# A change to a kernel

A Trainium2 kernel in Tile for eight cores. Each change is traced through the code before it is run; then its result is given, and at the end why.

## The inputs

From the reference program:

~~~python
kernel_name = 'mk_conv_preact_d2_conv_nchw256_746050'
~~~

The reference program's inputs, by name, type and shape, before any split over the cores:

~~~text
x: bfloat16 [8, 256, 128, 128]
L0_conv_Wp: bfloat16 [512, 256]
L0_conv_bp: bfloat16 [512]
L0_conv_Wm: bfloat16 [256, 256]
L0_conv_bm: bfloat16 [256]
L0_conv_alpha: bfloat16 [1]
L0_conv_beta: bfloat16 [1]
L1_conv_w1: bfloat16 [16, 256]
L1_conv_w2: bfloat16 [256, 16]
~~~

## The kernel

This version passes the check below. Parts that the changes do not touch are left out, as marked.

~~~python
import numpy as np
from concourse import mybir
import concourse.bass as bass
from concourse.libnrt import get_dma_mask_from_physical, PhysicalAddress, logical_to_physical_core_id
BF = mybir.dt.bfloat16
F32 = mybir.dt.float32
ACTF = mybir.ActivationFunctionType
ALU = mybir.AluOpType
# ... lines 9 to 15 stand in the diff
def _route(arm, rank):
    dst = logical_to_physical_core_id(arm.logical - arm.logical % 8 + rank, 0, trn_type="TRN2")
    pa = PhysicalAddress.from_phys(dst, node_id=arm.node_id_4)
    return pa, get_dma_mask_from_physical(arm.pa.phys, dst)
def _send(cc, arm, targets, src, sem):
    dsts = []
    for rank, ap in targets:
        pa, mask = _route(arm, rank)
        dsts.append(bass.Dst(ap, rid=pa.rid, pnc=pa.pnc, write_sem=sem.sem if hasattr(sem, "sem") else sem))
    cc.remote_dma_fused([bass.RemoteDMATransfer(dma_engine_mask=mask, src=src, dsts=dsts)])
def kernel(tc, ins, outs):
# ... lines 27 to 32 left out
    V, A, P, G = nc.vector, nc.scalar, nc.tensor, nc.gpsimd
    groups = [list(range(8))]
    pid = nc.sync.partition_id()
    is0 = nc.sync.snap(pid == 0)
    with ExitStack() as es:
        def pool(name, bufs):
            return es.enter_context(tc.sbuf_pool(name=name, bufs=bufs))
        def ppool(name, bufs):
# ... lines 41 to 48 stand in the diff
        oh_p = pool("oh", 5)
        land_p = pool("land", 3)
        w = pool("w", 2)
        u = pool("u", 1)
        sm = pool("sm", 2)
        ps_sim = ppool("ps_sim", 2)
        ps_bt = ppool("ps_bt", 2)
        ps_mm = ppool("ps_mm", 2)
# ... lines 57 to 59 left out
        eyeb_np = np.eye(128, dtype=np.float32)
        grp_np = np.kron(np.eye(16), np.ones((8, 8))).astype(np.float32)
        b32_np = np.kron(np.eye(4), np.ones((32, 32))).astype(np.float32)
        cmask_np = np.zeros((128, 2, 2), np.float32)
        for pch in range(128):
            cmask_np[pch, (pch // 32) // 2, (pch // 32) % 2] = 1
        par_np = np.zeros((128, 4), np.float32)
# ... lines 67 to 69 left out
        ex_np = np.zeros((128, 128), np.float32)
        ex_np[0:16] = grp_np[0:128:8]
        cst = np.concatenate([eyeb_np, grp_np, b32_np, cmask_np.reshape(128, 4), par_np, ex_np], axis=1)
        cst_sb = const.tile([128, 520], F32, name="cst_sb")
        nc.sync.dma_start(out=cst_sb[:], in_=nc.inline_tensor(cst, name="cst_all")[:, :])
        idf = cst_sb[:, 0:128]
        grp = cst_sb[:, 128:256]
        cmask = cst_sb[:, 384:388].rearrange("p (a b) -> p a b", a=2)
        exp16 = cst_sb[0:16, 392:520]
        par = cst_sb[:, 388:392]
        idb = const.tile([128, 128], BF, name="idb")
# ... lines 81 to 89 stand in the diff
        wmst = stg[:, 1, 0:512].rearrange("p (g c) -> p g c", g=2)
        nc.scalar.dma_start(out=wmst, in_=Wm.rearrange("(g p) c -> p g c", p=128))
        w1st = stg[0:16, 2, 0:256]
        nc.scalar.dma_start(out=w1st, in_=w1[:, :])
        w2st = stg[:, 3, 0:32].rearrange("p (g c) -> p g c", g=2)
        nc.scalar.dma_start(out=w2st, in_=w2.rearrange("(g p) c -> p g c", p=128))
        bst = const.tile([128, 2], BF, name="bst")
        nc.scalar.dma_start(out=bst[:], in_=bm.rearrange("(g p) -> p g", p=128))
        bpp_st = const.tile([128, 2], BF, name="bpp_st")
# ... lines 99 to 102 left out
        nc.scalar.dma_start(out=bpv_st, in_=bp.rearrange("(o d) -> o d", o=1).to_broadcast([128, 512]))
        ab_st = const.tile([128, 2], BF, name="ab_st")
        nc.scalar.dma_start(out=ab_st[:, 0:1], in_=alpha.rearrange("(o f) -> o f", o=1).to_broadcast([128, 1]))
        nc.scalar.dma_start(out=ab_st[:, 1:2], in_=beta.rearrange("(o f) -> o f", o=1).to_broadcast([128, 1]))
        bmc = const.tile([128, 2], F32, name="bmc")
        V.tensor_copy(out=bmc[:], in_=bst[:])
        bpp = const.tile([128, 2], F32, name="bpp")
        V.tensor_copy(out=bpp[:], in_=bpp_st[:])
        bpv = const.tile([128, 4, 32], F32, name="bpv")
        bpv5 = bpv_st.rearrange("p (g f t j) -> p g f t j", g=4, f=2, t=2)
        V.tensor_scalar(out=bpv[:], in0=bpv5[:, :, 0, 1, :], scalar1=par[:, 0:1], scalar2=None, op0=ALU.mult)
        V.scalar_tensor_tensor(out=bpv[:], in0=bpv5[:, :, 1, 1, :], scalar=par[:, 1:2], in1=bpv[:], op0=ALU.mult, op1=ALU.add)
        abf = const.tile([128, 2], F32, name="abf")
        V.tensor_copy(out=abf[:], in_=ab_st[:])
        WpT = const.tile([128, 2, 2, 8, 32], BF, name="WpT")
        for g in range(4):
            pt = ps_bt.tile([128, 4, 128], BF, name="bt_ps")
            for a in range(2):
                P.transpose(pt[:, a, :], wst[:, g, 128 * a:128 * a + 128], idb[:])
# ... lines 122 to 125 left out
        WmT = const.tile([128, 2, 256], BF, name="WmT")
        for a in range(2):
            pt = ps_bt.tile([128, 4, 128], BF, name="bt_ps")
            for g in range(2):
                P.transpose(pt[:, g, :], wmst[:, g, 128 * a:128 * a + 128], idb[:])
            V.tensor_copy(out=WmT[:, a, :], in_=pt[:, 0:2, :].rearrange("p g d -> p (g d)"))
        w1T = const.tile([128, 2, 16], F32, name="w1T")
        w2T = const.tile([16, 2, 128], F32, name="w2T")
        pt = ps_bt.tile([128, 4, 128], BF, name="bt_ps")
        for a in range(2):
            P.transpose(pt[:, a, 0:16], w1st[:, 128 * a:128 * a + 128], idb[0:16, 0:16])
            P.transpose(pt[0:16, 2 + a, :], w2st[:, a, :], idb[:])
        V.tensor_copy(out=w1T[:], in_=pt[:, 0:2, 0:16])
# ... lines 139 to 145 stand in the diff
        V.memset(lnk[:], 10 * float(np.log(2.0)))
        S = {}
        NPIX = 1.0 / (8 * 128 * 128)
        def group_stats(mean, src4, r_):
            V.tensor_scalar(out=mean, in0=src4[:, 0:2], scalar1=NPIX, scalar2=None, op0=ALU.mult)
            t2 = sm.tile([128, 2], F32, name="gs_t2")
            V.scalar_tensor_tensor(out=t2[:], in0=mean, scalar=-1.0, in1=mean, op0=ALU.mult, op1=ALU.mult)
            V.scalar_tensor_tensor(out=t2[:], in0=src4[:, 2:4], scalar=NPIX, in1=t2[:], op0=ALU.mult, op1=ALU.add)
            V.tensor_scalar(out=t2[:], in0=t2[:], scalar1=0.0, scalar2=1e-5, op0=ALU.max, op1=ALU.add)
            A.activation(t2[:], t2[:], ACTF.Ln)
            A.activation(r_, t2[:], ACTF.Exp, scale=-0.5)
        ev = {}
        def at(slot, phase, fn, *args):
# ... lines 159 to 207 stand in the diff
            for R in range(8):
# ... lines 209 to 219 stand in the diff
            P.matmul(pss[:, 0:4], lhsT=exp16, rhs=d["s4g"][:], start=True, stop=True)
            s4 = sm.tile([128, 4], F32, name="s4")
            V.tensor_copy(out=s4[:], in_=pss[:, 0:4])
            mean = sm.tile([128, 2], F32, name="mean1")
            rr = d["rr"] = sm.tile([128, 2], F32, name="rr1")
            group_stats(mean[:], s4[:], rr[:])
            mm = d["mm"] = sm.tile([128, 2, 2], BF, name="mm")
            V.tensor_copy(out=mm[:, 0, :], in_=mean[:])
            V.tensor_tensor(out=mm[:, 1, :], in0=mean[:], in1=mm[:, 0, :], op=ALU.subtract)
        def r3(n):
            d = S[n]
            Ws = d["Ws"] = w.tile([128, 2, 512], BF, name="Ws")
            for a in range(2):
                V.tensor_scalar(out=Ws[:, a, :], in0=WpT[:, a].rearrange("p t f j -> p (t f j)"), scalar1=d["rr"][:, a:a + 1], scalar2=None, op0=ALU.mult)
        def r4(n):
            d = S[n]
            Ws, mm, pb = d["Ws"], d["mm"], d["pb"]
            psb = ps_s.tile([128, 512], F32, name="small")
            for g in range(2):
                for a in range(2):
                    P.matmul(psb[:, 2 * g:2 * g + 2], lhsT=Ws[:, a, 128 * g:128 * g + 128], rhs=mm[:, :, a], start=(a == 0 and g == 0), stop=(a == 1), skip_group_check=True)
            for h in range(2):
                for a in range(2):
                    P.matmul(psb[:, 256:512], lhsT=mm[:, h, a:a + 1].to_broadcast([128, 128]), rhs=Ws[:, a, 256:512], start=False, stop=(h == 1 and a == 1), skip_group_check=True)
            bpc = d["bpc"] = sm.tile([128, 2], F32, name="bpc")
            pb2 = psb[:, 0:4].rearrange("p (g h) -> p g h", g=2)
            V.tensor_tensor(out=bpc[:], in0=bpp[:], in1=pb2[:, :, 0], op=ALU.subtract)
            V.tensor_tensor(out=bpc[:], in0=bpc[:], in1=pb2[:, :, 1], op=ALU.subtract)
            bsel = d["bsel"] = w.tile([128, 4, 32], F32, name="bsel")
            pv = psb[:, 256:512].rearrange("p (g f j) -> p g f j", g=4, f=2)
            V.scalar_tensor_tensor(out=bsel[:], in0=pv[:, :, 0, :], scalar=par[:, 2:3], in1=bpv[:], op0=ALU.mult, op1=ALU.add)
            V.scalar_tensor_tensor(out=bsel[:], in0=pv[:, :, 1, :], scalar=par[:, 3:4], in1=bsel[:], op0=ALU.mult, op1=ALU.add)
        def r5(n):
            d = S[n]
            Ws, bpc, pb = d["Ws"], d["bpc"], d["pb"]
# ... lines 255 to 318 stand in the diff
                    P.matmul(psq[:, 8 * q + 4 * g:8 * q + 4 * g + 4], lhsT=ysq[:, g, 128 * q:128 * q + 128], rhs=b32[:, 0:128:32], start=(q == 0 and g == 0), stop=True, skip_group_check=True)
            inv = d["inv", b] = sm.tile([128, 32], F32, name="inv")
            V.tensor_scalar(out=inv[:], in0=psq[:, 0:32], scalar1=1e-24, scalar2=float(2.0 ** 20), op0=ALU.max, op1=ALU.mult)
            A.activation(inv[:], inv[:], ACTF.Ln)
# ... lines 323 to 332 stand in the diff
            pq = d.pop(("sim", t))
            if t % 4 == 0:
                d["mx", t // 4] = sm.tile([128, 32], F32, name="mx")
            if t % 2 == 0:
                d["oh", t // 2] = oh_p.tile([128, 2, 512], BF, name="oh")
            mx, oh = d["mx", t // 4], d["oh", t // 2]
            j = 8 * (t % 4)
            V.tensor_reduce(out=mx[:, j:j + 8].rearrange("p (g f) -> p g f", f=2), in_=pq[:].rearrange("p (g s f) -> p g f s", g=4, f=2), axis=AX.X, op=ALU.max)
            mxb = mx[:, j:j + 8].rearrange("p (g o f) -> p g o f", g=4, o=1).to_broadcast([128, 4, 64, 2])
# ... lines 342 to 354 stand in the diff
            d = S[n]
            z = d["z", b] = sm.tile([128, 32], F32, name="z")
            V.tensor_tensor(out=z[:], in0=d.pop(("mx", b))[:], in1=d.pop(("inv", b))[:], op=ALU.mult)
            V.tensor_scalar(out=z[:], in0=z[:], scalar1=abf[:, 1:2], scalar2=-80.0, op0=ALU.add, op1=ALU.max)
            A.activation(z[:], z[:], ACTF.Exp, scale=-1.0)
        def z2(n, b):
            d = S[n]
            z = d.pop(("z", b))
            mv = d["mv", b] = sm.tile([128, 32], BF, name="mv")
            V.tensor_scalar(out=z[:], in0=z[:], scalar1=1.0, scalar2=None, op0=ALU.add)
            with nc.allow_low_precision("bf16 weights"):
                V.reciprocal(out=mv[:], in_=z[:])
        def mul(n, pr):
            d = S[n]
            mv = d["mv", pr // 2]
            t2 = pr % 2
            E_ = G if pr in POOLMUL else V
            mvb = mv[:, 16 * t2:16 * t2 + 16].rearrange("p (g o f) -> p g o f", g=8, o=1).to_broadcast([128, 8, 64, 2])
            ov = d["oh", pr][:].rearrange("p t (g s f) -> p (t g) s f", g=4, f=2)
# ... lines 374 to 381 stand in the diff
            if t % 4 == 0:
                d["BT", t // 4] = bt_p.tile([128, 4, 512], BF, name="BT")
            pag, pbt, oh, yv = d["pag"], d["pbt"], d["oh", pr], d["yv", pr]
# ... lines 385 to 493 stand in the diff
            for R in range(8):
                P.matmul(pss[:, 0:6], lhsT=d["every2"][:, R, :], rhs=idf[0:6, 0:6], start=(R == 0), stop=(R == 7))
            s6 = d["s6"] = sm.tile([128, 6], F32, name="s6")
            V.tensor_copy(out=s6[:], in_=pss[:, 0:6])
        def f2(n):
            d = S[n]
            s6 = d["s6"]
            psg = ps_s.tile([128, 512], F32, name="small")
            P.matmul(psg[:, 0:4], lhsT=grp, rhs=s6[:, 0:4], start=True, stop=True)
            mean = d["mean2"] = sm.tile([128, 2], F32, name="mean2")
            rr = d["rr2"] = sm.tile([128, 2], F32, name="rr2")
            group_stats(mean[:], psg, rr[:])
        def f3(n):
            d = S[n]
            s6, mean, rr = d["s6"], d["mean2"], d["rr2"]
            yc = sm.tile([128, 2], F32, name="yc")
            V.scalar_tensor_tensor(out=yc[:], in0=s6[:, 4:6], scalar=1.0 / 128, in1=mean[:], op0=ALU.mult, op1=ALU.subtract)
            V.tensor_tensor(out=yc[:], in0=yc[:], in1=rr[:], op=ALU.mult)
            psh = ps_s.tile([128, 512], F32, name="small")
            for a in range(2):
                P.matmul(psh[0:16, 0:1], lhsT=w1T[:, a, :], rhs=yc[:, a:a + 1], start=(a == 0), stop=(a == 1))
            h = d["h"] = sm.tile([16, 1], F32, name="h")
            V.tensor_scalar(out=h[:], in0=psh[0:16, 0:1], scalar1=0.0, scalar2=None, op0=ALU.max)
        def f4(n):
            d = S[n]
            psz = ps_s.tile([128, 512], F32, name="small")
            for a in range(2):
                P.matmul(psz[:, a:a + 1], lhsT=w2T[:, a, :], rhs=d["h"][:], start=(a == 0), stop=True, skip_group_check=True)
            sg = d["sg"] = sm.tile([128, 2], F32, name="sg")
            V.tensor_scalar(out=sg[:], in0=psz[:, 0:2], scalar1=-1.0, scalar2=80.0, op0=ALU.mult, op1=ALU.min)
            A.activation(sg[:], sg[:], ACTF.Exp)
        def f5(n):
            d = S[n]
            xt, sg, rr, mean = d["xt"], d["sg"], d["rr2"], d["mean2"]
            V.tensor_scalar(out=sg[:], in0=sg[:], scalar1=1.0, scalar2=None, op0=ALU.add)
            V.reciprocal(out=sg[:], in_=sg[:])
            V.tensor_tensor(out=sg[:], in0=sg[:], in1=rr[:], op=ALU.mult)
            Ac = sm.tile([128, 2], F32, name="Ac")
# ... lines 532 to 582 stand in the diff
                at(T + t - 1, 1, sim, n, t)
                at(T + t, 2, maxeq, n, t)
                at(T + 5 + t, 6, scat, n, t)
            for pr in range(8):
                at(T + 2 * pr + 2, 5, yval, n, pr)
                at(T + 4 * (pr // 2) + 4 + pr % 2, 5, mul, n, pr)
# ... lines 589 to 611 stand in the diff
                    fn(*args)
~~~

## The check

Each version is built for the chip and then run in the instruction-level simulator with its race detector on. The run must end, and the outputs must be finite and agree with the reference within bounds. A version can fail by a data race, a semaphore race, a deadlock, NaN or inf, wrong values, a read of memory that it has not written, or a refusal by the build. The simulator fills memory that was never written with NaN and refuses most reads of bytes that still belong to an earlier tile. Tile gives a tile its slot at its first write; tiles of one tag take their slots in the order in which the code first writes them, while other ready work may be reordered; a deadlock over slots is found when the kernel is built.

## Change 1, to the kernel above

~~~diff
--- before.py
+++ after.py
@@ -9,7 +9,7 @@
 AX = mybir.AxisListType
 NARM = 128
 def input_shard_spec():
-    return {"x": (None, None, ("core_a", "core_b", "hbm"), None)}
+    return {"x": (None, None, ("core_a", "core_b"), "hbm")}
 def _phys(arm, rank):
     tgt = arm.logical - arm.logical % 8 + rank
     return logical_to_physical_core_id(tgt, 0 if NARM == 128 else arm.logical // 128, trn_type="TRN2")
@@ -41,8 +41,8 @@
             return es.enter_context(tc.psum_pool(name=name, bufs=bufs))
         const = pool("const", 1)
         xp = pool("xp", 5)
+        ro_p = pool("ro", 2)
         yp_p = pool("yp", 2)
-        xf_p = pool("xf", 3)
         sq_p = pool("sq", 2)
         bt_p = pool("bt", 7)
         yv_p = pool("yv", 5)
@@ -81,9 +81,15 @@
         V.tensor_copy(out=idb[:], in_=idf)
         b32 = const.tile([128, 128], BF, name="b32")
         V.tensor_copy(out=b32[:], in_=cst_sb[:, 256:384])
-        dm = const.tile([128, 8], F32, name="dm")
-        eye8 = nc.inline_tensor(np.eye(8, dtype=np.float32), name="eye8")
-        nc.sync.dma_start(out=dm[:], in_=eye8[bass.ds(pid, 1), :].to_broadcast([128, 8]))
+        dm = const.tile([128, 2], F32, name="dm")
+        dg_np = np.zeros((8, 2), np.float32)
+        for r in range(8):
+            if r % 2 == r // 4:
+                dg_np[r, (r // 2) % 2] = 1
+        dgt = nc.inline_tensor(dg_np, name="dgt")
+        nc.sync.dma_start(out=dm[:], in_=dgt[bass.ds(pid, 1), :].to_broadcast([128, 2]))
+        pv_ = nc.vector.partition_id()
+        hb = nc.vector.snap(pv_ % 2)
         stg = land_p.tile([128, 7, 1024], BF, name="land")
         wst = stg[:, 0, 0:1024].rearrange("p (g c) -> p g c", g=4)
         nc.scalar.dma_start(out=wst, in_=Wp.rearrange("(g p) c -> p g c", p=128))
@@ -139,7 +145,7 @@
         V.tensor_copy(out=w2T[:], in_=pt[0:16, 2:4, :])
         Tbds = []
         for i in range(2):
-            tb = const.tile([128, 2, 4, 2, 32], BF, name=f"tbd{i}")
+            tb = const.tile([128, 4, 2, 32], BF, name=f"tbd{i}")
             G.memset(tb[:], 0.0)
             Tbds.append(tb)
         lnk = const.tile([128, 1], F32, name="lnk")
@@ -159,49 +165,37 @@
             ev.setdefault((slot, phase), []).append((fn, args))
         def load(n):
             d = S[n] = {}
-            xt = d["xt"] = xp.tile([128, 2, 2048], BF, name="xt")
-            for a in range(2):
-                nc.sync.dma_start(out=xt[:, a, :], in_=x[n, 128 * a:128 * a + 128].rearrange("p h w -> p (h w)"))
+            xt = d["xt"] = xp.tile([128, 2, 2, 1024], BF, name="xt")
+            for a in range(2):
+                nc.sync.dma_start(out=xt[:, :, a, :], in_=x[n, 128 * a:128 * a + 128].rearrange("p (k h) w -> p k (h w)", k=2))
+        def px(n, a, b, ln=512):
+            o = b * ln
+            return S[n]["xt"][:, o // 1024, a, o % 1024:o % 1024 + ln]
         def p_pool(n, a):
             d = S[n]
             xt = d["xt"]
             if a == 0:
                 d["own"] = w.tile([128, 64], F32, name="own")
                 d["st1"] = sm.tile([128, 4], F32, name="st1")
-            t1 = d["t1", a] = sq_p.tile([128, 2, 512], F32, name="v1a", tag="sq")
-            xa = xt[:, a, :].rearrange("p (h f) -> p h f", h=2)
-            G.tensor_tensor(out=t1[:], in0=xa[:, :, 0:512], in1=xa[:, :, 512:1024], op=ALU.add)
-            G.tensor_tensor(out=t1[:, :, 0:256], in0=t1[:, :, 0:256], in1=t1[:, :, 256:512], op=ALU.add)
+            t1 = d["t1", a] = sq_p.tile([128, 4, 256], F32, name="v1a", tag="sq")
+            for k in range(2):
+                xa = xt[:, k, a, :].rearrange("p (h f) -> p h f", h=2)
+                G.tensor_tensor(out=t1[:, 2 * k:2 * k + 2], in0=xa[:, :, 0:256], in1=xa[:, :, 256:512], op=ALU.add)
             G.tensor_tensor(out=t1[:, :, 0:128], in0=t1[:, :, 0:128], in1=t1[:, :, 128:256], op=ALU.add)
-            A.activation(junk[:], xt[:, a, :], ACTF.Square, accum_out=d["st1"][:, 2 + a:3 + a])
+            G.tensor_tensor(out=t1[:, :, 0:64], in0=t1[:, :, 0:64], in1=t1[:, :, 64:128], op=ALU.add)
+            A.activation(junk[:].rearrange("p (k f) -> p k f", k=2), xt[:, :, a, :], ACTF.Square, accum_out=d["st1"][:, 2 + a:3 + a])
         def p_red(n, a):
             d = S[n]
-            V.tensor_reduce(out=d["own"][:, 32 * a:32 * a + 32].rearrange("p (g b) -> p g b", g=2),
-                            in_=d.pop(("t1", a))[:, :, 0:128].rearrange("p g (b e) -> p g b e", e=8), axis=AX.X, op=ALU.add)
+            V.tensor_reduce(out=d["own"][:, 32 * a:32 * a + 32].rearrange("p (g b) -> p g b", g=4),
+                            in_=d.pop(("t1", a))[:, :, 0:64].rearrange("p g (b e) -> p g b e", e=8), axis=AX.X, op=ALU.add)
         def p_stat(n):
             d = S[n]
             own, st = d["own"], d["st1"]
             V.tensor_reduce(out=st[:, 0:2], in_=own[:].rearrange("p (a b) -> p a b", a=2), axis=AX.X, op=ALU.add)
             pss = ps_s.tile([128, 512], F32, name="small")
             P.matmul(pss[0:4, 0:16], lhsT=st[:], rhs=grp[:, 0:128:8], start=True, stop=True)
-            pay = sm.tile([4, 16], F32, name="pay1")
+            pay = d["pay1"] = sm.tile([4, 16], F32, name="pay1")
             V.tensor_copy(out=pay[:], in_=pss[0:4, 0:16])
-            every = d["every"] = u.tile([4, 8, 16], F32, name="every1")
-            pl = d["pl"] = u.tile([128, 4, 64], F32, name="pl")
-            with tc.collective(replica_groups=groups, shared_outs=[every[:], pl[:]], sems=2, stream="e1") as cc:
-                inc = cc.remote_dma_broadcast_einops(every[:], pay[:], remote_sem=cc.sems[0], repeat="R p f -> S p R f")
-                cc.wait_inc(cc.sems[0], inc, acquire=[every[:]])
-                for arm in tc.SwitchCoreId([mybir.EngineType.Pool], n=NARM):
-                    r = arm.logical % 8
-                    m = r % 4
-                    G.tensor_copy(out=pl[:, m, :], in_=own[:])
-                    _send(cc, arm, [(r ^ k, pl[:, m, :]) for k in range(1, 4)], own[:], cc.sems[1])
-                cc.wait_inc(cc.sems[1], 48, acquire=[pl[:]])
-        def xf_copy(n, fw):
-            d = S[n]
-            xf = d["xf", fw] = xf_p.tile([128, 2, 1024], BF, name="xf")
-            for a in range(2):
-                G.tensor_copy(out=xf[:, a, :].rearrange("p (r c) -> p r c", r=16), in_=d["xt"][:, a, :].rearrange("p (r w c) -> p w r c", r=16, w=2)[:, fw])
         def r1(n):
             d = S[n]
             pss = ps_s.tile([128, 512], F32, name="small")
@@ -209,11 +203,8 @@
                 P.matmul(pss[0:16, 0:4], lhsT=d["every"][:, R, :], rhs=idf[0:4, 0:4], start=(R == 0), stop=(R == 7))
             s4g = d["s4g"] = sm.tile([16, 4], F32, name="s4g")
             V.tensor_copy(out=s4g[:], in_=pss[0:16, 0:4])
-            pb = d["pb"] = u.tile([128, 2, 2, 64], BF, name="pb")
-            pl5 = d["pl"][:].rearrange("p m (a h f b) -> p a f m h b", a=2, h=2, f=2)
-            for a in range(2):
-                for f in range(2):
-                    V.tensor_scalar(out=pb[:, a, f, :].rearrange("p (m h b) -> p m h b", m=4, h=2), in0=pl5[:, a, f], scalar1=1.0 / 64, scalar2=None, op0=ALU.mult)
+            pb = d["pb"] = u.tile([128, 2, 64], BF, name="pb")
+            V.tensor_scalar(out=pb[:].rearrange("p a (m s) -> p a m s", m=2), in0=d["pl"][:].rearrange("p m (a s) -> p a m s", a=2), scalar1=1.0 / 64, scalar2=None, op0=ALU.mult)
         def r2(n):
             d = S[n]
             pss = ps_s.tile([128, 512], F32, name="small")
@@ -255,64 +246,60 @@
             psc = ps_s.tile([128, 512], F32, name="small")
             for g in range(2):
                 for a in range(2):
-                    P.matmul(psc[:, 128 * g:128 * g + 128], lhsT=Ws[:, a, 128 * g:128 * g + 128], rhs=pb[:, a].rearrange("p f s -> p (f s)"),
+                    P.matmul(psc[:, 64 * g:64 * g + 64], lhsT=Ws[:, a, 128 * g:128 * g + 128], rhs=pb[:, a],
                              start=(a == 0 and g == 0), stop=(a == 1), skip_group_check=True)
-            cp = d["cp"] = u.tile([128, 256], F32, name="cp")
-            csq = d["csq"] = u.tile([128, 256], BF, name="csq")
+            cp = d["cp"] = u.tile([128, 128], F32, name="cp")
+            csq = d["csq"] = u.tile([128, 128], BF, name="csq")
             for g in range(2):
-                A.activation(cp[:, 128 * g:128 * g + 128], psc[:, 128 * g:128 * g + 128], ACTF.Identity, bias=bpc[:, g:g + 1])
-                A.activation(csq[:, 128 * g:128 * g + 128], psc[:, 128 * g:128 * g + 128], ACTF.Square, bias=bpc[:, g:g + 1])
-            pbd = d["pbd"] = u.tile([128, 4, 64, 2], BF, name="pbd")
-            G.tensor_copy(out=pbd[:], in_=pb[:].rearrange("p a f (s o) -> p (a f) s o", o=1).to_broadcast([128, 4, 64, 2]))
+                A.activation(cp[:, 64 * g:64 * g + 64], psc[:, 64 * g:64 * g + 64], ACTF.Identity, bias=bpc[:, g:g + 1])
+                A.activation(csq[:, 64 * g:64 * g + 64], psc[:, 64 * g:64 * g + 64], ACTF.Square, bias=bpc[:, g:g + 1])
+            pbd = d["pbd"] = u.tile([128, 2, 64, 2], BF, name="pbd")
+            G.tensor_copy(out=pbd[:], in_=pb[:].rearrange("p a (s o) -> p a s o", o=1).to_broadcast([128, 2, 64, 2]))
         def r6(n):
             d = S[n]
             psn = ps_s.tile([128, 512], F32, name="small")
-            P.matmul(psn[:, 0:256], lhsT=b32[:], rhs=d["csq"][:], start=True, stop=True)
-            cn = d["cn"] = u.tile([128, 256], F32, name="cn")
-            V.tensor_scalar(out=cn[:], in0=psn[:, 0:256], scalar1=1e-24, scalar2=float(2.0 ** 20), op0=ALU.max, op1=ALU.mult)
+            P.matmul(psn[:, 0:128], lhsT=b32[:], rhs=d["csq"][:], start=True, stop=True)
+            cn = d["cn"] = u.tile([128, 128], F32, name="cn")
+            V.tensor_scalar(out=cn[:], in0=psn[:, 0:128], scalar1=1e-24, scalar2=float(2.0 ** 20), op0=ALU.max, op1=ALU.mult)
             A.activation(cn[:], cn[:], ACTF.Ln)
             A.activation(cn[:], cn[:], ACTF.Exp, scale=-0.5, bias=lnk[:])
         def r7(n):
             d = S[n]
             cn, cp = d["cn"], d["cp"]
             V.scalar_tensor_tensor(out=cn[:], in0=cn[:], scalar=abf[:, 0:1], in1=cp[:], op0=ALU.mult, op1=ALU.mult)
-            cbd = d["cbd"] = w.tile([128, 2, 2, 2, 64, 2], BF, name="cbd")
-            for f in range(2):
-                for g in range(2):
-                    src = cn[:, 128 * g + 64 * f:128 * g + 64 * f + 64]
-                    for fp in range(2):
-                        G.tensor_tensor(out=cbd[:, g, f, :, :, fp],
-                                        in0=src.rearrange("p (o s) -> p o s", o=1).to_broadcast([128, 2, 64]),
-                                        in1=cmask[:, :, fp:fp + 1].to_broadcast([128, 2, 64]), op=ALU.mult)
+            cbd = d["cbd"] = w.tile([128, 2, 2, 64, 2], BF, name="cbd")
+            for g in range(2):
+                for fp in range(2):
+                    G.tensor_tensor(out=cbd[:, g, :, :, fp],
+                                    in0=cn[:, 64 * g:64 * g + 64].rearrange("p (o s) -> p o s", o=1).to_broadcast([128, 2, 64]),
+                                    in1=cmask[:, :, fp:fp + 1].to_broadcast([128, 2, 64]), op=ALU.mult)
         def r8(n):
             d = S[n]
             pbd, Ws = d["pbd"], d["Ws"]
             psv = ps_s.tile([128, 512], F32, name="small")
-            for f in range(2):
-                for a in range(2):
-                    P.matmul(psv[:, 256 * f:256 * f + 256], lhsT=pbd[:, 2 * a + f].rearrange("p s o -> p (s o)"),
-                             rhs=Ws[:, a, 256:512], start=(a == 0 and f == 0), stop=(a == 1), skip_group_check=True)
-            cvs = d["cvs"] = w.tile([128, 8, 33], F32, name="cvs")
+            for a in range(2):
+                P.matmul(psv[:, 0:256], lhsT=pbd[:, a].rearrange("p s o -> p (s o)"), rhs=Ws[:, a, 256:512], start=(a == 0), stop=(a == 1))
+            cvs = d["cvs"] = w.tile([128, 4, 33], F32, name="cvs")
             G.memset(cvs[:, :, 32:33], 1.0)
-            pv4 = psv[:].rearrange("p (wg f j) -> p wg f j", wg=8, f=2)
+            pv4 = psv[:, 0:256].rearrange("p (g f j) -> p g f j", g=4, f=2)
             A.activation(cvs[:, :, 0:32], pv4[:, :, 0, :], ACTF.Copy, scale=par[:, 0:1])
             V.scalar_tensor_tensor(out=cvs[:, :, 0:32], in0=pv4[:, :, 1, :], scalar=par[:, 1:2], in1=cvs[:, :, 0:32], op0=ALU.mult, op1=ALU.add)
-        def yconv(n, fw, hh, g):
-            d = S[n]
-            if hh == 0 and g == 0:
-                d["yp", fw] = yp_p.tile([128, 2, 1024], BF, name="yp")
+        def yconv(n, b, g):
+            d = S[n]
+            if b % 2 == 0 and g == 0:
+                d["yp", b // 2] = yp_p.tile([128, 2, 1024], BF, name="yp")
             if g == 0:
-                d["ysq", fw, hh] = sq_p.tile([128, 2, 512], BF, name="ysq")
-            yp, ysq = d["yp", fw], d["ysq", fw, hh]
+                d["ysq", b] = sq_p.tile([128, 2, 512], BF, name="ysq")
+            yp, ysq = d["yp", b // 2], d["ysq", b]
             pm = ps_mm.tile([128, 512], F32, name="mm")
             for a in range(2):
-                P.matmul(pm[:], lhsT=d["Ws"][:, a, 128 * g:128 * g + 128], rhs=d["xf", fw][:, a, 512 * hh:512 * hh + 512], start=(a == 0), stop=(a == 1))
-            sl = slice(512 * hh, 512 * hh + 512)
+                P.matmul(pm[:], lhsT=d["Ws"][:, a, 128 * g:128 * g + 128], rhs=px(n, a, b), start=(a == 0), stop=(a == 1))
+            sl = slice(512 * (b % 2), 512 * (b % 2) + 512)
             A.activation(yp[:, g, sl], pm[:], ACTF.Identity, bias=d["bpc"][:, g:g + 1])
             G.tensor_tensor(out=ysq[:, g, :], in0=yp[:, g, sl], in1=yp[:, g, sl], op=ALU.mult)
         def norm(n, b):
             d = S[n]
-            ysq = d.pop(("ysq", b // 2, b % 2))
+            ysq = d.pop(("ysq", b))
             psq = ps_s.tile([128, 512], F32, name="small")
             for q in range(4):
                 for g in range(2):
@@ -323,10 +310,10 @@
             A.activation(inv[:], inv[:], ACTF.Exp, scale=-0.5, bias=lnk[:])
         def sim(n, t):
             d = S[n]
-            fw, q = t // 8, t % 8
+            q = t % 8
             pq = d["sim", t] = ps_sim.tile([128, 512], F32, name="sim")
             for g in range(2):
-                P.matmul(pq[:, 256 * g:256 * g + 256], lhsT=d["yp", fw][:, g, 128 * q:128 * q + 128], rhs=d["cbd"][:, g, fw].rearrange("p a s b -> p (a s b)"),
+                P.matmul(pq[:, 256 * g:256 * g + 256], lhsT=d["yp", t // 8][:, g, 128 * q:128 * q + 128], rhs=d["cbd"][:, g].rearrange("p a s b -> p (a s b)"),
                          start=(g == 0), stop=True, skip_group_check=True)
         def maxeq(n, t):
             d = S[n]
@@ -342,13 +329,12 @@
             V.tensor_tensor(out=oh[:, t % 2].rearrange("p (g s f) -> p g s f", g=4, f=2), in0=pq[:].rearrange("p (g s f) -> p g s f", g=4, f=2), in1=mxb, op=ALU.is_equal)
         def yval(n, pr):
             d = S[n]
-            fw, q = pr // 4, 2 * (pr % 4)
             yv = d["yv", pr] = yv_p.tile([128, 2, 8, 33], BF, name="yv")
             G.memset(yv[:, :, :, 32:33], 1.0)
             pm = ps_mm.tile([128, 512], F32, name="mm")
             for qq in range(2):
                 for a in range(2):
-                    P.matmul(pm[:, 256 * qq:256 * qq + 256], lhsT=d["xf", fw][:, a, 128 * (q + qq):128 * (q + qq + 1)], rhs=d["Ws"][:, a, 256:512],
+                    P.matmul(pm[:, 256 * qq:256 * qq + 256], lhsT=px(n, a, 2 * pr + qq, 128), rhs=d["Ws"][:, a, 256:512],
                              start=(qq == 0 and a == 0), stop=(a == 1), skip_group_check=True)
             A.copy(out=yv[:, :, :, 0:32].rearrange("p t f j -> p (t f) j"), in_=pm[:].rearrange("p (f j) -> p f j", j=32))
         def z1(n, b):
@@ -374,8 +360,8 @@
             E_.tensor_tensor(out=ov, in0=ov, in1=mvb, op=ALU.mult)
         def scat(n, t):
             d = S[n]
-            pr, fw, q = t // 2, t // 8, t % 8
-            if q == 0:
+            pr = t // 2
+            if t == 0:
                 d["pag"] = ps_ag.tile([128, 4, 66], F32, name="pag")
             if t % 2 == 0:
                 d["pbt"] = ps_bt.tile([128, 8, 128], BF, name="bt_ps")
@@ -385,109 +371,87 @@
             for g in range(4):
                 lw = oh[:, t % 2, 128 * g:128 * g + 128]
                 P.matmul(pag[:, g, :], lhsT=lw, rhs=yv[:, t % 2, 2 * g:2 * g + 2, :].rearrange("p f j -> p (f j)"),
-                         start=(q == 0 and g == 0), stop=(q == 7), skip_group_check=True)
+                         start=(t == 0 and g == 0), stop=(t == 15), skip_group_check=True)
                 P.transpose(pbt[:, 2 * g + t % 2, :], lw, idb[:])
             if t % 2 == 1:
                 d.pop(("oh", pr)), d.pop(("yv", pr))
                 BT = d["BT", t // 4]
                 A.copy(out=BT[:, :, 256 * (pr % 2):256 * (pr % 2) + 256], in_=pbt[:].rearrange("p (g t) l -> p g (t l)", g=4))
-            if q == 7:
-                if fw == 0:
-                    d["part"] = u.tile([128, 264], F32, name="part")
-                p4 = d["part"][:].rearrange("p (w g j) -> p w g j", w=2, g=4)
-                A.activation(p4[:, fw], pag[:, :, 0:33], ACTF.Copy, scale=par[:, 0:1])
-                V.scalar_tensor_tensor(out=p4[:, fw], in0=pag[:, :, 33:66], scalar=par[:, 1:2], in1=p4[:, fw], op0=ALU.mult, op1=ALU.add)
-        def sendE2(n):
-            d = S[n]
-            part = d["part"]
-            l2 = d["l2"] = u.tile([128, 3, 264], F32, name="l2")
-            with tc.collective(replica_groups=groups, shared_outs=[l2[:]], sems=1, stream="e2", alternate_barrier_sems=True) as cc:
-                for arm in tc.SwitchCoreId([mybir.EngineType.Pool], n=NARM):
-                    r = arm.logical % 8
-                    _send(cc, arm, [(r ^ k, l2[:, k - 1, :]) for k in range(1, 4)], part[:], cc.sems[0])
-                cc.wait_inc(cc.sems[0], 48, acquire=[l2[:]])
+            if t == 15:
+                part = d["part"] = u.tile([128, 4, 33], F32, name="part")
+                V.tensor_scalar(out=part[:], in0=pag[:, :, 0:33], scalar1=par[:, 0:1], scalar2=None, op0=ALU.mult)
+                V.scalar_tensor_tensor(out=part[:], in0=pag[:, :, 33:66], scalar=par[:, 1:2], in1=part[:], op0=ALU.mult, op1=ALU.add)
         def d1(n):
             d = S[n]
             part, l2, cvs = d["part"], d["l2"], d["cvs"]
-            tot = d["tot"] = u.tile([128, 8, 33], F32, name="tot")
-            tf = tot[:].rearrange("p g j -> p (g j)")
-            G.tensor_tensor(out=tf, in0=part[:], in1=cvs[:].rearrange("p w j -> p (w j)"), op=ALU.add)
-            for k in range(3):
-                G.tensor_tensor(out=tf, in0=tf, in1=l2[:, k, :], op=ALU.add)
-        def d2(n):
-            d = S[n]
-            tot, bsel = d["tot"], d["bsel"]
-            rc = sm.tile([128, 8], F32, name="rc")
+            tot = d["tot"] = u.tile([128, 4, 33], F32, name="tot")
+            V.tensor_tensor(out=tot[:], in0=part[:], in1=cvs[:], op=ALU.add)
+            V.tensor_tensor(out=tot[:], in0=tot[:], in1=l2[:], op=ALU.add)
+            rc = sm.tile([128, 4], F32, name="rc")
             V.reciprocal(out=rc[:], in_=tot[:, :, 32])
-            V.tensor_tensor(out=tot[:, :, 0:32], in0=tot[:, :, 0:32], in1=rc[:].rearrange("p (g o) -> p g o", o=1).to_broadcast([128, 8, 32]), op=ALU.mult)
+            V.tensor_tensor(out=tot[:, :, 0:32], in0=tot[:, :, 0:32], in1=rc[:].rearrange("p (g o) -> p g o", o=1).to_broadcast([128, 4, 32]), op=ALU.mult)
+            V.tensor_tensor(out=tot[:, :, 0:32], in0=tot[:, :, 0:32], in1=d["bsel"][:], op=ALU.add)
             tb = Tbds[n % 2]
-            t4 = tot[:].rearrange("p (w g) j -> p w g j", w=2)
-            for fw in range(2):
-                V.tensor_tensor(out=t4[:, fw, :, 0:32], in0=t4[:, fw, :, 0:32], in1=bsel[:], op=ALU.add)
             for f in range(2):
-                A.activation(tb[:].rearrange("p w g f j -> p (w g) f j")[:, :, f, :], tot[:, :, 0:32], ACTF.Copy, scale=par[:, f:f + 1])
+                A.activation(tb[:, :, f, :], tot[:, :, 0:32], ACTF.Copy, scale=par[:, f:f + 1])
         def d3(n):
             d = S[n]
             tb = Tbds[n % 2]
             ptt = ps_bt.tile([128, 8, 128], BF, name="bt_ps")
-            for i in range(4):
-                P.transpose(ptt[:, i, :], tb[:, i // 2, 2 * (i % 2):2 * (i % 2) + 2].rearrange("p g f j -> p (g f j)"), idb[:])
-            Tt = d["Tt"] = u.tile([128, 4, 128], BF, name="Tt")
-            A.copy(out=Tt[:], in_=ptt[:, 0:4, :])
+            for i in range(2):
+                P.transpose(ptt[:, i, :], tb[:, 2 * i:2 * i + 2].rearrange("p g f j -> p (g f j)"), idb[:])
+            Tt = d["Tt"] = u.tile([128, 2, 128], BF, name="Tt")
+            V.tensor_copy(out=Tt[:], in_=ptt[:, 0:2, :])
         def d4(n):
             d = S[n]
             Tt = d["Tt"]
-            Gs = d["Gs"] = u.tile([128, 2, 4, 256], BF, name="Gs")
+            Gs = d["Gs"] = u.tile([128, 4, 256], BF, name="Gs", tag="gs")
             for gg in range(2):
                 sl = slice(64 * gg, 64 * gg + 64)
-                for fw in range(2):
-                    pg = ps_mm.tile([128, 512], F32, name="mm")
-                    for g2 in range(2):
-                        P.matmul(pg[:, 256 * g2:256 * g2 + 256], lhsT=Tt[sl, 2 * fw + g2, :], rhs=WmT[sl, g2, :], start=(g2 == 0), stop=True, skip_group_check=True)
-                    A.copy(out=Gs[:, fw, gg::2, :], in_=pg[:].rearrange("p (g d) -> p g d", g=2))
+                pg = ps_mm.tile([128, 512], F32, name="mm")
+                for g2 in range(2):
+                    P.matmul(pg[:, 256 * g2:256 * g2 + 256], lhsT=Tt[sl, g2, :], rhs=WmT[sl, g2, :], start=(g2 == 0), stop=True, skip_group_check=True)
+                A.copy(out=Gs[:, gg::2, :], in_=pg[:].rearrange("p (g d) -> p g d", g=2))
         def dconv(n, c):
             d = S[n]
-            xt, Gs = d["xt"], d["Gs"]
+            Gs = d["Gs"]
             b, a = c // 2, c % 2
-            fw, hh = b // 2, b % 2
             if c == 0:
                 d["sa"] = sm.tile([128, 2, 4], F32, name="sa")
                 d["st2"] = sm.tile([128, 6], F32, name="st2")
-                d["trc"] = sm.tile([128, 2, 8], F32, name="trc")
-            x16 = xt[:].rearrange("p a (r c) -> p a r c", r=16)
-            xv = x16[:, a, 8 * hh:8 * hh + 8, 64 * fw:64 * fw + 64]
+                d["trc"] = sm.tile([128, 2, 2], F32, name="trc")
+            xv = px(n, a, b)
             BT = d["BT", b]
             pm = ps_mm.tile([128, 512], F32, name="mm")
             act = a == 1
             for g in range(4):
-                P.matmul(pm[:], lhsT=Gs[:, fw, g, 128 * a:128 * a + 128], rhs=BT[:, g, :], start=(g == 0), stop=(g == 3 and not act))
+                P.matmul(pm[:], lhsT=Gs[:, g, 128 * a:128 * a + 128], rhs=BT[:, g, :], start=(g == 0), stop=(g == 3 and not act))
             acc = d["sa"][:, a, b:b + 1]
             if act:
                 P.matmul(pm[:], lhsT=idb[:], rhs=xv, start=False, stop=True)
-                A.activation(xv, pm[:].rearrange("p (r c) -> p r c", r=8), ACTF.Identity, bias=bmc[:, a:a + 1], accum_out=acc)
+                A.activation(xv, pm[:], ACTF.Identity, bias=bmc[:, a:a + 1], accum_out=acc)
             else:
-                V.scalar_tensor_tensor(out=xv, in0=pm[:].rearrange("p (r c) -> p r c", r=8), scalar=bmc[:, a:a + 1], in1=xv, op0=ALU.add, op1=ALU.add, accum_out=acc)
+                V.scalar_tensor_tensor(out=xv, in0=pm[:], scalar=bmc[:, a:a + 1], in1=xv, op0=ALU.add, op1=ALU.add, accum_out=acc)
         def d5(n, a):
             d = S[n]
             xt, st, trc = d["xt"], d["st2"], d["trc"]
-            A.activation(junk[:], xt[:, a, :], ACTF.Square, accum_out=st[:, 2 + a:3 + a])
-            base = xt[:, a, :]
-            cand = bass.AP(tensor=base.tensor, offset=base.offset, ap=[base.ap[0], [16, 8], [129, 16]])
-            V.tensor_reduce(out=trc[:, a, :], in_=cand, axis=AX.X, op=ALU.add)
+            A.activation(junk[:].rearrange("p (k f) -> p k f", k=2), xt[:, :, a, :], ACTF.Square, accum_out=st[:, 2 + a:3 + a])
+            base = xt[:, 0, a, :]
+            tmp = sm.tile([128, 2, 2], F32, name="dtmp")
+            for k in range(2):
+                cand = bass.AP(tensor=base.tensor, offset=base.offset + 2048 * k + 16 * k, ap=[base.ap[0], [32, 2], [65, 16]])
+                V.tensor_reduce(out=tmp[:, k, :], in_=cand, axis=AX.X, op=ALU.add)
+            V.tensor_tensor(out=trc[:, a, :], in0=tmp[:, 0, :], in1=tmp[:, 1, :], op=ALU.add)
         def d6(n):
             d = S[n]
             st, trc = d["st2"], d["trc"]
             V.tensor_reduce(out=st[:, 0:2], in_=d["sa"][:], axis=AX.X, op=ALU.add)
-            V.tensor_tensor(out=trc[:], in0=trc[:], in1=dm[:].rearrange("p (o k) -> p o k", o=1).to_broadcast([128, 2, 8]), op=ALU.mult)
+            V.tensor_tensor(out=trc[:], in0=trc[:], in1=dm[:].rearrange("p (o k) -> p o k", o=1).to_broadcast([128, 2, 2]), op=ALU.mult)
             V.tensor_reduce(out=st[:, 4:6], in_=trc[:], axis=AX.X, op=ALU.add)
             pss = ps_s.tile([128, 512], F32, name="small")
             P.matmul(pss[0:6, 0:128], lhsT=st[:], rhs=idf, start=True, stop=True)
-            pay = u.tile([6, 128], F32, name="pay2")
+            pay = d["pay2"] = u.tile([6, 128], F32, name="pay2")
             V.tensor_copy(out=pay[:], in_=pss[0:6, 0:128])
-            every = d["every2"] = u.tile([6, 8, 128], F32, name="every2")
-            with tc.collective(replica_groups=groups, shared_outs=[every[:]], sems=1, stream="e3") as cc:
-                inc = cc.remote_dma_broadcast_einops(every[:], pay[:], remote_sem=cc.sems[0], repeat="R p f -> S p R f")
-                cc.wait_inc(cc.sems[0], inc, acquire=[every[:]])
         def f1(n):
             d = S[n]
             pss = ps_s.tile([128, 512], F32, name="small")
@@ -532,51 +496,120 @@
             V.tensor_scalar(out=Ac[:], in0=sg[:], scalar1=1.0, scalar2=None, op0=ALU.add)
             Bc = sm.tile([128, 2], F32, name="Bc")
             V.scalar_tensor_tensor(out=Bc[:], in0=sg[:], scalar=-1.0, in1=mean[:], op0=ALU.mult, op1=ALU.mult)
-            for a in range(2):
-                V.tensor_scalar(out=xt[:, a, :], in0=xt[:, a, :], scalar1=Ac[:, a:a + 1], scalar2=Bc[:, a:a + 1], op0=ALU.mult, op1=ALU.add)
-        def e4(n, j):
-            d = S[n]
-            xt = d["xt"]
-            a, h = j // 2, j % 2
-            land = land_p.tile([128, 7, 1024], BF, name="land")
-            hs = slice(1024 * h, 1024 * h + 1024)
-            with tc.collective(replica_groups=groups, shared_outs=[land[:]], sems=1, stream="e4", alternate_barrier_sems=True) as cc:
+            sx = d["sx"] = u.tile([128, 2, 1024], BF, name="sx")
+            ro = d["ro"] = ro_p.tile([128, 2, 16, 128], BF, name="ro")
+            xm = xt[:].rearrange("p k a f -> p (k a f)")
+            for a in range(2):
+                V.tensor_scalar(out=sx[:, a, :], in0=xm[:, bass.ds(2048 * (1 - hb) + 1024 * a, 1024)], scalar1=Ac[:, a:a + 1], scalar2=Bc[:, a:a + 1], op0=ALU.mult, op1=ALU.add)
+            for a in range(2):
+                V.tensor_scalar(out=ro[:, a, :, bass.ds(64 * hb, 64)], in0=xm[:, bass.ds(2048 * hb + 1024 * a, 1024)].rearrange("p (r c) -> p r c", c=64), scalar1=Ac[:, a:a + 1], scalar2=Bc[:, a:a + 1], op0=ALU.mult, op1=ALU.add)
+        def f6(n):
+            d = S[n]
+            V.tensor_copy(out=d["ro"][:].rearrange("p a r c -> p (a r) c")[:, :, bass.ds(64 * (1 - hb), 64)], in_=d["rx"][:].rearrange("p a (r c) -> p (a r) c", c=64))
+        blk = {}
+        def enter(B):
+            outs_, bid = [], 0
+            its = sorted(comms[B])
+            for kind, n, j in its:
+                d = S[n]
+                if kind == "E1":
+                    d["every"] = u.tile([4, 8, 16], F32, name="every1")
+                    d["pl"] = u.tile([128, 2, 64], F32, name="pl")
+                    outs_ += [d["every"][:], d["pl"][:]]
+                elif kind == "E2":
+                    d["l2"] = u.tile([128, 4, 33], F32, name="l2")
+                    outs_.append(d["l2"][:])
+                elif kind == "E3":
+                    d["every2"] = u.tile([6, 8, 128], F32, name="every2")
+                    outs_.append(d["every2"][:])
+                elif kind == "E5":
+                    d["rx"] = u.tile([128, 2, 1024], BF, name="rx")
+                    outs_.append(d["rx"][:])
+                else:
+                    d["land", j] = land_p.tile([128, 7, 1024], BF, name="land")
+                    outs_.append(d["land", j][:])
+            ns = len(its) + sum(k == "E1" for k, _, _ in its)
+            cm = tc.collective(replica_groups=groups, shared_outs=outs_, sems=ns, stream="s%d" % (B // 4 % 2), alternate_barrier_sems=True)
+            blk[B] = (cm, cm.__enter__(), its)
+        def body(B):
+            cm, cc, its = blk.pop(B)
+            si = iter(cc.sems)
+            sems = {it: [next(si) for _ in range(2 if it[0] == "E1" else 1)] for it in its}
+            for it in its:
+                kind, n, j = it
+                if kind in ("E1", "E3"):
+                    d = S[n]
+                    ev_, pay = (d["every"], d["pay1"]) if kind == "E1" else (d["every2"], d["pay2"])
+                    inc = cc.remote_dma_broadcast_einops(ev_[:], pay[:], remote_sem=sems[it][0], repeat="R p f -> S p R f")
+                    cc.wait_inc(sems[it][0], inc, acquire=[ev_[:]])
+            p2p = [it for it in its if it[0] != "E3"]
+            if p2p:
                 for arm in tc.SwitchCoreId([mybir.EngineType.Pool], n=NARM):
                     r = arm.logical % 8
+                    sent = False
+                    for it in p2p:
+                        kind, n, j = it
+                        d = S[n]
+                        sem = sems[it][-1]
+                        if kind == "E1":
+                            m = (r // 2) % 2
+                            G.tensor_copy(out=d["pl"][:, m, :], in_=d["own"][:])
+                            _send(cc, arm, [(r ^ 2, d["pl"][:, m, :])], d["own"][:], sem)
+                            sent = True
+                        elif kind == "E2":
+                            _send(cc, arm, [(r ^ 2, d["l2"][:])], d["part"][:], sem)
+                            sent = True
+                        elif kind == "E5":
+                            _send(cc, arm, [(r ^ 1, d["rx"][:])], d["sx"][:], sem)
+                            sent = True
+                        elif r != 0:
+                            src = d["ro"][:, j // 2].rearrange("p r c -> p (r c)")[:, 1024 * (j % 2):1024 * (j % 2) + 1024]
+                            _send(cc, arm, [(0, d["land", j][:, r - 1, :])], src, sem)
+                            sent = True
+                    if not sent:
+                        cc.wait_entry_barrier(synchronizes=[S[n]["land", j][:] for k, n, j in p2p])
                     if r == 0:
-                        cc.wait_entry_barrier(synchronizes=[land[:]])
-                        cc.wait_inc(cc.sems[0], 80, acquire=[land[:]])
-                    else:
-                        pa, mask = _route(arm, 0)
-                        cc.remote_dma(land[:, r - 1, :], xt[:, a, hs], remote_sem=cc.sems[0], pid=pa.pnc, routing_id=pa.rid, dma_engine_mask=mask)
-            o = out[n, 128 * a:128 * a + 128].rearrange("p (r f) w -> p r (f w)", r=16)
-            o = o.rearrange("p (r h) w -> p r h w", h=2) if False else out[n, 128 * a:128 * a + 128].rearrange("p (r h f) w -> p r h (f w)", r=8, h=2)
-            nc.sync.dma_start(out=o[:, 0, h, :], in_=xt[:, a, hs], cond=is0)
-            for r in range(1, 8):
-                nc.sync.dma_start(out=o[:, r, h, :], in_=land[:, r - 1, :], cond=is0)
-            if j == 3:
-                S.pop(n)
+                        for it in p2p:
+                            if it[0] == "E4":
+                                cc.wait_inc(sems[it][0], 80, acquire=[S[it[1]]["land", it[2]][:]])
+            for it in p2p:
+                d = S[it[1]]
+                if it[0] != "E4":
+                    cc.wait_inc(sems[it][-1], 16, acquire=[d[{"E1": "pl", "E2": "l2", "E5": "rx"}[it[0]]][:]])
+            cm.__exit__(None, None, None)
+            for kind, n, j in its:
+                if kind == "E4":
+                    d = S[n]
+                    a, h = j // 2, j % 2
+                    o = out[n, 128 * a:128 * a + 128].rearrange("p (r h f) w -> p r h (f w)", r=8, h=2)
+                    nc.sync.dma_start(out=o[:, 0, h, :], in_=d["ro"][:, a].rearrange("p r c -> p (r c)")[:, 1024 * h:1024 * h + 1024], cond=is0)
+                    for r in range(1, 8):
+                        nc.sync.dma_start(out=o[:, r, h, :], in_=d["land", j][:, r - 1, :], cond=is0)
+                    if j == 3:
+                        S.pop(n)
         junk = const.tile([128, 2048], BF, name="junk")
         POOLMUL = (1, 5)
+        comms = {}
+        def comm(B, *it):
+            comms.setdefault(B, []).append(it)
         for n in range(NI):
             T = 16 * n
-            at(max(T - 21, -21 - 2 + 2 * n) if n < 2 else T - 21, 9, load, n)
+            at(T - 20 if n >= 2 else -22 + n, 9, load, n)
             for a in range(2):
                 at(T - 18 + 2 * a, 3, p_pool, n, a)
-                at(T - 16 + 2 * a, 7, p_red, n, a)
-            at(T - 13, 7, p_stat, n)
+                at(T - 16 + 2 * a, 0, p_red, n, a)
+            at(T - 14, 0, p_stat, n)
+            comm(T - 14, "E1", n, 0)
             at(T - 10, 7, r1, n)
             at(T - 9, 7, r2, n)
-            at(T - 9, 8, xf_copy, n, 0)
             at(T - 8, 7, r3, n)
             at(T - 7, 7, r4, n)
             at(T - 6, 7, r5, n)
             at(T - 5, 7, r6, n)
             at(T - 4, 7, r7, n)
             at(T - 3, 7, r8, n)
-            at(T - 1, 8, xf_copy, n, 1)
             for c in range(8):
-                at(T - 6 + 2 * c, 3, yconv, n, c // 4, (c // 2) % 2, c % 2)
+                at(T - 6 + 2 * c, 3, yconv, n, c // 2, c % 2)
             for b, s_ in enumerate((-1, 3, 7, 11)):
                 at(T + s_, 4, norm, n, b)
             for t in range(16):
@@ -589,23 +622,28 @@
             for b in range(4):
                 at(T + 4 * b + 3, 5, z1, n, b)
                 at(T + 4 * b + 4, 0, z2, n, b)
-            at(T + 20, 8, sendE2, n)
-            at(T + 23, 8, d1, n)
-            at(T + 24, 8, d2, n)
-            at(T + 25, 7, d3, n)
-            at(T + 26, 7, d4, n)
+            comm(T + 22, "E2", n, 0)
+            at(T + 25, 8, d1, n)
+            at(T + 26, 7, d3, n)
+            at(T + 27, 7, d4, n)
             for c in range(8):
-                at(T + 27 + 2 * c, 3, dconv, n, c)
-            at(T + 40, 8, d5, n, 0)
-            at(T + 42, 3, d5, n, 1)
-            at(T + 42, 4, d6, n)
-            at(T + 44, 7, f1, n)
-            at(T + 45, 0, f2, n)
-            at(T + 45, 7, f3, n)
-            at(T + 46, 0, f4, n)
-            at(T + 46, 7, f5, n)
+                at(T + 28 + (0, 1, 3, 5, 7, 9, 11, 12)[c], 3, dconv, n, c)
+            at(T + 39, 8, d5, n, 0)
+            at(T + 41, 0, d5, n, 1)
+            at(T + 42, 0, d6, n)
+            comm(T + 42, "E3", n, 0)
+            at(T + 45, 7, f1, n)
+            at(T + 46, 0, f2, n)
+            at(T + 46, 7, f3, n)
+            at(T + 47, 0, f4, n)
+            at(T + 47, 7, f5, n)
+            comm(T + 50, "E5", n, 0)
+            at(T + 53, 7, f6, n)
             for j in range(4):
-                at(T + 47 + 3 * j, 8, e4, n, j)
+                comm(T + 54 + 4 * j, "E4", n, j)
+        for B in comms:
+            at(B - 2, 9, enter, B)
+            at(B, 9, body, B)
         with tc.manual_schedule():
             for key in sorted(ev):
                 for fn, args in ev[key]:
~~~

### Trace

1. Hunks in order.
 - `input_shard_spec`: rows split over core_a and core_b, columns over hbm; local x becomes 32 rows by 64 columns.
 - Pools: `ro` (2) added, `xf` (3) removed.
 - `dm` becomes [128, 2] from `dgt`; `hb` is a register on Vector.
 - `Tbds` lose one dim.
 - `load`, `px`, `p_pool`, `p_red`, `p_stat`: `xt` is [128, 2, 2, 1024]; `pay1` is kept in `S`; the collective moves out.
 - `r1`, `r5` to `r8`: `pb`, `cp`, `csq`, `pbd`, `cn`, `cbd`, `cvs` halve.
 - `yconv`, `norm`, `sim`, `yval`, `scat`: `yconv` and `yval` read `xt` through `px`; one `pag` over 16 steps.
 - `d1` absorbs `d2`; `d3` to `d6` shrink; `f5` writes `sx` and `ro`; `f6` is new.
 - `enter`/`body` replace the four collectives; new slots for `load`, `p_red`, `p_stat` and from `d1` on.

2. Geometry. With r = 4*core_a + 2*core_b + hbm, r holds rows 32*(r//2) onward and columns 64*(r%2) onward. A 64 by 64 fold is shared by r and r^2, which matches `_send(cc, arm, [(r ^ 2, ...` for `pl` and `l2`. In `p_pool`, 2048 pixels become 4 groups of 8 rows; 512 folds to 256, 128, 64, then `e=8` gives 8 columns, so `own` holds 4*8 = 32 per `a`. Two cores give 64 centres, and `1.0 / 64` matches the 8 by 8 block.

3. Diagonal. Global row 64*core_a + 32*core_b + i equals column 64*hbm + j only if core_a = hbm, with j = 32*core_b + i. `dg_np` tests `r % 2 == r // 4` and picks `(r // 2) % 2`. For k = 1 the offset is 2048 + 16, then steps 32 and 65: row i = 16, column 16 or 48. The last element is 2064 + 32 + 15*65 = 3071 relative to `a` = 0, which is inside block k = 1. This is correct.

4. Output exchange. `sx` takes block k = 1 - hb, and the partner keeps exactly that block. `ro` gets its own columns at 64*hb, and `f6` fills 64*(1 - hb). Kept rows begin at 32*(r//2) + 16*hb = 16*r, as the output view expects. `f5` at T+47, body E5 at T+50, `f6` at T+53 and E4 from T+54 are in producing order.

5. Do blocks overlap? Offsets -14, 22, 42, 50, 54, 58, 62, 66 with T = 16n are all 2 mod 4. `enter` runs at B-2 and `body` at B, so block B exits before block B+4 enters at B+2. For n = 0, B = -14 enters at -16 after the load at -22; payload `pay1` comes at -14 phase 0, before phase 9. In that list `p_red(n,1)` is appended before `p_stat`, so order holds. B = 66 carries E1(5), E4(0,3), E5(1) where NI allows: 4 semaphores, and `ns` counts 3 + 1.

6. Counts. E1, E2 and E5 have one sender in the same four cores. The old 48 for three senders means 16 each, so 16 agrees. E4 still has seven senders and 80, with the mask from the same `_route`, so the count carries over. Rank 0 without a send takes `cc.wait_entry_barrier`; otherwise its own send is present. How a collective held open across other traced work behaves is not in the printed lines.

7. Space. Added, the small `dtmp` aside: `ro` 2*8192, `sx` 4096, `rx` 4096. Removed: `xf` 3*4096. That is +12288. Savings: `Gs` 2048, `l2` 2640, `cbd` 2*1024, `cvs` 2*528, `Tbds` 1024, `pl`, `pbd`, `cp`, `cn`, `Tt` 512 each, `part`, `tot` 528 each, `pb`, `csq` 256 each. The sum is 12944, so the total does not grow.

8. Slots, pool by pool.
 - `xt` (5): load T-20, last read `f5` T+47, sixth load T+60.
 - `ro` (2): T+47 to body T+66, third at T+79.
 - `bt` (7): first write of b = 0 is about T+6, freed at `dconv` c = 1, T+29; the eighth comes about T+34.
 - `gs` (1): T+27 to T+40, next T+43.
 - `sx` (1): T+47 to T+50, next T+63.
 - `l2`: T+20 to T+25, next T+36.
 - `cvs` in `w` (2): `r8` T-3 to `d1` T+25, third at T+29.

9. Also in `w` (2): `bsel`. Its write is in `r4`: `V.scalar_tensor_tensor(out=bsel[:], in0=pv[:, :, 0, :], ...`, at (T-7, 7). Its last read is now in `d1`: `V.tensor_tensor(out=tot[:, :, 0:32], in0=tot[:, :, 0:32], in1=d["bsel"][:], op=ALU.add)`, at (T+25, 8). Before the change the read stood in `d2` at (T+24, 8).
 By hand: `bsel`(0) is written at (-7, 7), `bsel`(1) at (9, 7), `bsel`(2) at (25, 7). Two slots are taken after n = 1. `for key in sorted(ev)` issues (25, 7) before (25, 8). So `r4(2)` asks for a third slot while `d1(0)`, the reader that would free the first, stands behind it. A middle trip, n = 3: `r4(3)` at (41, 7), `d1(1)` at (41, 8). The same holds for every later image.

10. Can that be broken? Both instructions are on Vector, and the events run inside `with tc.manual_schedule():`. The Trainium skill describes the Vector queue as strict FIFO, so a write waiting for a release by a later Vector instruction never starts. If the schedule keeps traced order, this is a cycle. The escape is a scheduler that lifts `d1(0)` over the stalled write; nothing in `d1(0)` needs `r4(2)`. Printed lines do not show whether manual scheduling permits that. NI's value is left out; the branch `n >= 2` in the load slot and five `xt` slots point to at least three images.

11. Remaining places. `yp` (2): third write at T+10, first freed by `sim` t = 7 at T+6. `ysq` (2): b + 2 is written at T+2+4b, after `norm` b at T-1+4b. `pag` starts its one group at t = 0 and drains at t = 15, T+20, before the next start at T+21. `d5(n,0)` at T+39 phase 8 follows `dconv` c = 6 at T+39 phase 3. Nothing else exceeds its slots.

12. Weighing. The arithmetic of the new layout, the exchanges and semaphore counts hold. The one fault found is the `bsel` lifetime, moved from one slot before to one phase after the third write. It would be met at build as a slot deadlock. The uncertainty is whether the scheduler may move the reader ahead. The forecast is a deadlock.

Verdict before the run: it deadlocks (chance of passing: 34 in 100).

### Result

The version deadlocked.

~~~text
concourse.bass_interp.DeadlockException: Deadlock detected!
Tile bsel_2132 (needed by I-2133, InstTensorScalarPtr from kernel.py::241) is waiting for a slot of tag 'bsel' (without tag= or offset=, a tile's tag is its name) of pool 'w' (bufs=2); all of that tag's slots are held by bsel_1188, bsel_580.
If the tiles on a line above must be live at the same time, raise bufs= for their tag or give some of them another tag.
Core 0, ins I-2134, InstTensorScalarPtr from kernel.py::242 deadlocked waiting for instruction I-2133, InstTensorScalarPtr from kernel.py::241 to complete in instruction I-2134
Core 0, ins I-2136, InstTensorTensor from kernel.py::388 deadlocked waiting for instruction I-2134, InstTensorScalarPtr from kernel.py::242 to start in instruction I-2136
Core 0, ins I-2137, InstTensorTensor from kernel.py::389 deadlocked waiting for instruction I-2136, InstTensorTensor from kernel.py::388 to complete in instruction I-2137
Core 0, ins I-2139, InstReciprocal from kernel.py::391 deadlocked waiting for instruction I-2137, InstTensorTensor from kernel.py::389 to complete in instruction I-2139
Core 0, ins I-2140, InstTensorTensor from kernel.py::392 deadlocked waiting for instruction I-2139, InstReciprocal from kernel.py::391 to complete in instruction I-2140
Core 0, ins I-2140, InstTensorTensor from kernel.py::392 deadlocked waiting for instruction I-2137, InstTensorTensor from kernel.py::389 to complete in instruction I-2140
Core 0, ins I-2141, InstTensorTensor from kernel.py::393 deadlocked waiting for instruction I-2140, InstTensorTensor from kernel.py::392 to complete in instruction I-2141
Core 0, ins I-2141, InstTensorTensor from kernel.py::393 deadlocked waiting for instruction I-2137, InstTensorTensor from kernel.py::389 to complete in instruction I-2141
Core 0, ins I-2142, InstActivation from kernel.py::396 deadlocked waiting for instruction I-2141, InstTensorTensor from kernel.py::393 to complete in instruction I-2142
[cut]
~~~

## Why change 1 failed

Another version passed the same check. Against the failing version:

~~~diff
--- before.py
+++ after.py
@@ -623,7 +623,7 @@
                 at(T + 4 * b + 3, 5, z1, n, b)
                 at(T + 4 * b + 4, 0, z2, n, b)
             comm(T + 22, "E2", n, 0)
-            at(T + 25, 8, d1, n)
+            at(T + 25, 0, d1, n)
             at(T + 26, 7, d3, n)
             at(T + 27, 7, d4, n)
             for c in range(8):
~~~

The message names tile `bsel_2132` waiting in pool `w` (bufs=2) while `bsel_1188` and `bsel_580` hold the slots. The tile is taken in `r4` by `V.scalar_tensor_tensor(out=bsel[:], in0=pv[:, :, 0, :], ...` at `at(T - 7, 7, r4, n)`. Its last reader now stands in `d1`, `in1=d["bsel"][:]`, at `at(T + 25, 8, d1, n)`.

For n = 2, T = 32, so `r4` falls at (25, 7); `d1` of n = 0 falls at (25, 8). Images 0 and 1 hold both slots. The write I-2133 needs the slot of image 0, which is free only after the read I-2141. The printed chain runs back: I-2141 waits on I-2140 and I-2137, I-2137 on I-2136, I-2136 on I-2134 to start, and I-2134 on I-2133. The printed lines do not show the link by which the read frees the slot; that link follows from the code.

The rule is in the message: all slots of the tag are held. The order comes from `sorted(ev)` under `tc.manual_schedule()`. The earlier kernel was protected because the read stood in `d2` at (T + 24, 8), before (T + 25, 7).

The repair, `at(T + 25, 0, d1, n)`, puts the read at (25, 0), ahead of (25, 7). It ends the lifetime before the third write, so it cures the cycle.

On a chip. The build stops while the instructions are being ordered, so no program exists and nothing reaches a chip.

The trace in hindsight. The forecast was right, and by the real cause. Step 9 decided it: `bsel`(2) at (25, 7), two slots, and the reader at (25, 8). The space sums of step 7 (12288 added, 12944 saved), the block residues of step 5 and the slot lifetimes of steps 8 and 11 come out the same when recounted.

Step 10 left two doubts open. The message settles both: a third `bsel` tile exists, so there are at least three images, and the traced order is kept, since I-2136 waits for I-2134 to start. Steps 6 and 10 rested partly on parts left out, and said so. No second fault was named.

To carry over. When a change merges or reschedules the last reader of a tile in a hand-ordered pipeline, compare the (slot, phase) of that reader with the first write of the tile that comes `bufs` tiles later in the same tag (`bufs` images later where, as with `bsel`, each image takes one), down to the phase when the slots are equal.
